# A change to a kernel

A Trainium2 kernel in raw Bass. Each change is traced through the code before it is run; then its result is given, and at the end why.

## The inputs

From the reference program:

~~~python
kernel_name = 'mk_gnn_resnorm_d4_gnn_r32_69cb88'
~~~

The reference program's inputs, by name, type and shape:

~~~text
x: float32 [3125, 128]
src: int32 [103125]
dst: int32 [103125]
edge_weight: float32 [103125]
L0_gnn_weight: float32 [128, 128]
L0_gnn_b: float32 [128]
L1_gnn_W: float32 [128, 128]
L1_gnn_att_src: float32 [4, 32]
L1_gnn_att_dst: float32 [4, 32]
L1_gnn_gat_bias: float32 [128]
L1_gnn_skip_W: float32 [128, 128]
L1_gnn_skip_b: float32 [128]
L1_gnn_ln_g: float32 [128]
L1_gnn_ln_b: float32 [128]
L2_gnn_Wq: float32 [128, 128]
L2_gnn_Wk: float32 [128, 128]
L2_gnn_Wv: float32 [128, 128]
L2_gnn_Wo: float32 [128, 128]
L3_gnn_w1_l: float32 [128, 256]
L3_gnn_w1_r: float32 [128, 256]
L3_gnn_b1: float32 [256]
L3_gnn_w2_l: float32 [256, 128]
L3_gnn_w2_r: float32 [256, 128]
L3_gnn_b2: float32 [128]
~~~

## The kernel

This version passes the check below. Parts that the changes do not touch are left out, as marked.

~~~python
from contextlib import ExitStack
import concourse.bass as bass
from concourse import mybir
F32 = mybir.dt.float32
BF16 = mybir.dt.bfloat16
I32 = mybir.dt.int32
I16 = mybir.dt.int16
ALU = mybir.AluOpType
ACT = mybir.ActivationFunctionType
AX_X = mybir.AxisListType.X
P = 128
N = 3125
D = 128
E = 103125
NT = -(-N // P)
NP = NT * P
REST = N - (NT - 1) * P
BANK = 512
CW = 400
NCW = NP // CW
HALF = NP // 2
HB = NCW // 2
UN = 5
HEADS = 4
PAIR = 64
C = D // HEADS
NCH = -(-E // P)
ECT = -(-NCH // P)
# ... lines 29 to 31 left out
WD = 3
# ... lines 33 to 35 left out
LW = 8
LAPS = 4 * (NP // (4 * WD * LW))
ROWS = LAPS * LW * WD
WT = -(-(LAPS * LW + 1) // P)
# ... lines 40 to 42 left out
RING = 2
# ... lines 44 to 46 left out
ROUNDING = 1.5 * 2 ** 23
BIG = 1.0e30
# ... lines 49 to 54 stand in the diff
        self.x = ins["x"]
        self.src = ins["src"]
        self.dst = ins["dst"]
# ... lines 58 to 63 left out
        self.L1_gnn_gat_bias = ins["L1_gnn_gat_bias"]
        self.L1_gnn_skip_W = ins["L1_gnn_skip_W"]
        self.L1_gnn_skip_b = ins["L1_gnn_skip_b"]
        self.L1_gnn_ln_g = ins["L1_gnn_ln_g"]
        self.L1_gnn_ln_b = ins["L1_gnn_ln_b"]
        self.L2_gnn_Wq = ins["L2_gnn_Wq"]
        self.L2_gnn_Wk = ins["L2_gnn_Wk"]
# ... lines 71 to 78 left out
class NormBuffers:
    def __init__(self, sb, layer):
        self.s6 = sb(f"{layer}_ln_s6", [P, NT, 6])
        self.mean = sb(f"{layer}_ln_mean", [P, NT])
        self.dif = sb(f"{layer}_ln_dif", [P, NT])
        self.var = sb(f"{layer}_ln_var", [P, NT])
        self.root = sb(f"{layer}_ln_root", [P, NT])
def edge_tables(nc, k):
    with ExitStack() as ctx:
        def sb(name, shape, dt=F32):
            return ctx.enter_context(nc.sbuf_tensor(name, shape, dt))
        def sem(name):
            return ctx.enter_context(nc.semaphore(name))
# ... lines 92 to 95 left out
        pair = sb("pair", [P, ECT, P, 2])
# ... lines 97 to 117 left out
        own = sb("own", [P, WT, 2 * P])
# ... lines 119 to 125 left out
        end = sb("end", [P, WT])
        crowd = sb("crowd", [P, WT])
        first = sb("first", [P, WT])
        more = sb("more", [P, WT])
        past = sb("past", [P, WT])
        before = sb("before", [P, WT])
        nought = sb("nought", [P, 2 * (NP - ROWS) * NP // P])
        ps = ctx.enter_context(nc.psum_tensor("ps_tab", [P, 8, BANK], F32))
# ... lines 134 to 141 left out
        block = ctx.enter_context(nc.Block())
# ... lines 143 to 219 left out
            def step(ins):
                count[0] += 1
                ins.then_inc(dve_done, 1)
                dve.wait_ge(dve_done, count[0])
# ... lines 224 to 367 left out
        def sb(name, shape, dt=F32):
            return ctx.enter_context(nc.sbuf_tensor(name, shape, dt))
        def sem(name):
            return ctx.enter_context(nc.semaphore(name))
# ... lines 372 to 375 left out
        ps = ctx.enter_context(nc.psum_tensor("bm_ps", [P, 8, BANK], F32))
        used, lows, made, copied, redo_step, redo_made, redo_used, redo_copied, redo_stored = map(
            sem, ("bm_used", "bm_lows", "bm_made", "bm_copied", "bm_redo_step", "bm_redo_made", "bm_redo_used",
                  "bm_redo_copied", "bm_redo_stored"))
        stored = [[sem(f"bm_stored{s}{h}") for h in range(2)] for s in range(2)]
        block = ctx.enter_context(nc.Block())
# ... lines 382 to 517 left out
def tile_columns(t, width=D, per_bank=4):
    return t // per_bank, (t % per_bank) * width
def flat(ps, columns=NP):
    return ps[:, :, :].rearrange("p b c -> p (b c)")[:, 0:columns]
def tiles_of(ps):
    return flat(ps).rearrange("p (t d) -> p t d", d=D)
def project(pe, ps, left, weights):
    for t in range(NT):
        b, c = tile_columns(t)
        for n, (lt, w) in enumerate(zip(left, weights)):
            last = pe.matmul(ps[:, b, c:c + D], lt[:, t * P:(t + 1) * P], w, start=n == 0, stop=True,
                             skip_group_check=n > 0)
    return last
def turn(pe, ps, nodes, ident):
    for t in range(NT):
        b, c = tile_columns(t)
        last = pe.transpose(ps[:, b, c:c + P], nodes[:, t, :], ident)
    return last
# ... lines 536 to 538 left out
        last = pe.transpose(ps[:, b, c:c + P], feats[:, t * P:(t + 1) * P], ident)
# ... lines 540 to 543 left out
class Chain:
    def __init__(self, eng, sem):
        self.eng, self.sem, self.n = eng, sem, 0
    def step(self, ins):
        self.n += 1
        ins.then_inc(self.sem, 1)
        self.eng.wait_ge(self.sem, self.n)
def normalise(dve, ch, b, src, dst, var_ready, root_ready, n):
    for t in range(NT):
        last = dve.bn_stats(b.s6[:, t, :], src[:, t, :])
# ... lines 554 to 565 left out
    wide = [P, SPLIT, D]
    src, dst = src[:, 0:SPLIT], dst[:, 0:SPLIT]
# ... lines 568 to 570 left out
def normalise_rest(act, b, src, dst, var_ready, root_ready, n):
    act.wait_ge(var_ready, 2 * n - 1)
    act.activation(b.root[:], b.var[:], ACT.Sqrt).then_inc(root_ready, 1)
    act.wait_ge(var_ready, 2 * n)
    for t in range(SPLIT, NT):
        last = act.activation(dst[:, t], src[:, t], ACT.Identity, scale=b.root[:, t:t + 1], bias=b.mean[:, t:t + 1])
    last.then_inc(root_ready, 1)
def load_rows(sp, tile, matrix, t):
    return sp.dma_start(tile.rearrange("p (t h l) -> p t h l", t=1, l=SL), matrix[:, bass.ds(t, 1)])
# ... lines 580 to 590 left out
def mean_over_edges(nc, k, name, nodes, out_t, inv_deg, load_inv):
    with ExitStack() as ctx:
        def sem(what):
            return ctx.enter_context(nc.semaphore(f"{name}_{what}"))
        ring = ctx.enter_context(nc.sbuf_tensor(f"{name}_ring", [P, UN, NP], F32))
        left = ctx.enter_context(nc.sbuf_tensor(f"{name}_left", [P, UN, D], F32))
        counts = ctx.enter_context(nc.sbuf_tensor(f"{name}_counts", [P, UN, NP], BF16))
        parts = ctx.enter_context(nc.sbuf_tensor(f"{name}_parts", [P, UN, PARTS, D], BF16))
        ps = ctx.enter_context(nc.psum_tensor(f"{name}_ps", [P, 8, BANK], F32))
        loaded = [sem(f"loaded{u}") for u in range(UN)]
# ... lines 601 to 604 left out
        block = ctx.enter_context(nc.Block())
# ... lines 606 to 612 left out
        def _(sp):
            load_tiles(sp, k.count_sr, ring, used, loaded)
            if load_inv:
                sp.dma_start(inv_deg[:], k.inv_deg_d.partition_broadcast(P)).then_inc(inv_in, 16)
        @block.gpsimd
        def _(pool):
            with pool.Fori(0, NT // UN) as lap:
                for u in range(UN):
# ... lines 621 to 624 left out
                    own = ring[:, u, bass.ds(t * P, P)]
# ... lines 626 to 650 left out
        def _(dve):
            def few():
                with dve.Fori(0, NT // UN) as lap:
                    for u in range(UN):
# ... lines 655 to 664 left out
                        dve.tensor_copy(counts[:, u, :], ring[:, u, :]).then_inc(rounded, 1)
# ... lines 666 to 668 left out
            dve.wait_ge(used, UN + NT)
            if load_inv:
# ... lines 671 to 677 stand in the diff
        def sem(name):
            return ctx.enter_context(nc.semaphore(name))
        TWO = 2
        WIDE = TWO * P
        SUPERS = -(-NT // TWO)
        LAST = SUPERS - 1
# ... lines 684 to 690 left out
        GROUPS = ((0, 12), (12, 20), (20, 25))
        PLACES = (((0, 0, 3), (1, 3, 3), (2, 6, 3), (7, 9, 3)), ((0, 12, 3), (1, 15, 3), (2, 18, 2)),
# ... lines 693 to 699 stand in the diff
        count_t = sb("gr_count_t", [P, NT, WIDE])
        r = sb("gr_r", [P, TWO, NP])
        wide_watt = sb("gr_wide_watt", [P, HEADS, P])
        e_flat = e[:].rearrange("p t c -> p (t c)")
        XT = e_flat[:, 0:NP]
        HT = e_flat[:, NP:2 * NP]
        agg = r[:, 0, :]
        T = r[:, 1, :].rearrange("p (t d) -> p t d", d=D)
        left = e_flat[:, 0:UN * D].rearrange("p (u d) -> p u d", d=D)
# ... lines 709 to 716 left out
        eps = sb("gr_eps", [P, 1])
        norm = NormBuffers(sb, "gcn")
# ... lines 719 to 724 left out
        node = sb("gr_node", [P, TWO, TWO * (C + 1)])
        ps = ctx.enter_context(nc.psum_tensor("gr_ps", [P, 8, BANK], F32))
        spread, rows_made, rows_kept = map(sem, ("gr_spread", "gr_rows_made", "gr_rows_kept"))
        gcn_in = [sem(f"gr_gcn_in{u}") for u in range(UN)]
        (weights_in, gcn_left, gcn_used, sums_by_act, sums_by_dve, layered, rectified, turned_h, normed, var_ready,
         root_ready, x_ready, x_turned, xt_out, headed, heads_out, watt_step, padded) = map(
            sem, ("gr_weights_in", "gr_gcn_left", "gr_gcn_used", "gr_sums_by_act", "gr_sums_by_dve", "gr_layered",
                  "gr_rectified", "gr_turned_h", "gr_normed", "gr_var", "gr_root", "gr_x_ready", "gr_x_turned",
                  "gr_xt_out", "gr_headed", "gr_heads_out", "gr_watt_step", "gr_padded"))
        loaded = [sem(f"gr_loaded{j}") for j in range(TWO)]
        (set_up, looped, masked, bests, small, ranged, turned, raised, weighed, summed, drained, joined, kept, turned_n,
         taken_n, stored, held, opened, levelled,
         held_sp) = map(
            sem, ("gr_set_up", "gr_looped", "gr_masked", "gr_bests", "gr_small", "gr_ranged", "gr_turned", "gr_raised",
# ... lines 739 to 744 stand in the diff
        def need(eng, what, value):
            if not isinstance(value, int) or value > 0:
                eng.wait_ge(what, value)
        def is_super(g, which):
            return isinstance(g, int) and g == which
        def width(g):
            return 1 if is_super(g, LAST) else TWO
# ... lines 752 to 763 left out
        def counts_done(g):
            return g * 5 + (2 * width(g) + 1)
        @block.sync
        def _(sp):
# ... lines 768 to 780 stand in the diff
                    for j in range(width(g + 1)):
                        load(g + 1, j)
# ... lines 783 to 790 stand in the diff
            for s, a in ((0, k.L1_gnn_att_src), (1, k.L1_gnn_att_dst)):
                sp.dma_start(att[:, s].rearrange("p h c -> p (h c)"), a.rearrange("h c -> (h c)").partition_broadcast(P)
                             ).then_inc(weights_in, 16)
            with sp.Fori(0, NT // UN) as lap:
# ... lines 795 to 807 stand in the diff
            pool.memset(eps[:], EPS_LN).then_inc(set_up, 1)
            pool.memset(heads[:], 1.0).then_inc(set_up, 1)
            with pool.Fori(0, NT // UN) as lap:
                for u in range(UN):
                    t = lap * UN + u
                    pool.wait_ge(gcn_used, t + 1)
                    pool.tensor_copy(left[:, u, :].unsqueeze(1), k.X[:, bass.ds(t, 1), :]).then_inc(gcn_left, 1)
            def super_tile(g):
                for j in range(width(g)):
                    pool.wait_ge(loaded[j], g * 16 + 16)
                    own = count[:, j, bass.ds((g * TWO + j) * P, P)]
# ... lines 819 to 828 left out
        def _(pe):
# ... lines 830 to 850 left out
            def turn_x(n):
                pe.wait_ge(x_ready, n + 1)
                for t in range(*GROUPS[n]):
                    b, c = tile_columns(t)
                    last = pe.transpose(ps[:, b, c:c + P], k.X[:, t, :], k.ident[:])
                last.then_inc(x_turned, 1)
# ... lines 857 to 997 left out
        def _(act):
# ... lines 999 to 1009 left out
            def take_counts(g, part):
# ... lines 1011 to 1016 left out
                for j in range(w if part < 2 else 1):
                    act.wait_ge(turned_n, g * 5 + (part * w + j + 1))
# ... lines 1019 to 1022 left out
                    else:
                        act.activation(count_t[:, 2 * CUT, 0:w * P], ps[:, 0, 0:w * P], ACT.Copy).then_inc(taken_n, 1)
            def drain(g, h):
                act.wait_ge(summed, g * HEADS + (h + 1))
                act.activation(out_t[:], ps[:, 7, 0:P], ACT.Copy).then_inc(drained, 1)
# ... lines 1028 to 1035 stand in the diff
                    before = h > 0 or not is_super(g, 0)
                    for i in range(PIECES):
                        power(g, h, i)
# ... lines 1039 to 1058 left out
            def deviate(n):
                tiles = slice(*GROUPS[n])
                act.wait_ge(var_ready, n + 1)
                act.activation(norm.root[:, tiles], norm.var[:, tiles], ACT.Sqrt, scale=1.0 / D, bias=eps[:]
                               ).then_inc(root_ready, 1)
            def take_x(n):
                first, end = GROUPS[n]
                act.wait_ge(x_turned, n + 1)
                act.activation(XT[:, first * P:end * P], flat(ps)[:, first * P:end * P], ACT.Copy).then_inc(xt_out, 1)
            def take_heads(n):
                act.wait_ge(headed, n + 1)
                for b, first, tiles in PLACES[n]:
                    own = slice(first, first + tiles)
# ... lines 1072 to 1111 left out
        def _(dve):
# ... lines 1113 to 1212 left out
            steps = Chain(dve, normed)
# ... lines 1214 to 1239 left out
            best(0, 1, 0)
            best(0, 1, 1)
# ... lines 1242 to 1345 stand in the diff
        def sem(name):
            return ctx.enter_context(nc.semaphore(name))
        RING = 4
        PIECES = ((4, 0, 4), (5, 4, 4), (6, 8, 4), (4, 12, 4), (5, 16, 4), (6, 20, 4), (4, 24, 1))
# ... lines 1350 to 1372 stand in the diff
                step(t, t % RING, t // RING)
        def exists(t, by):
# ... lines 1375 to 1401 stand in the diff
                halves = 1 if (first + n) * P <= HALF else 2
                pe.wait_ge(weighed, t * 2 + (2 * RING + halves))
# ... lines 1404 to 1407 left out
                last.then_inc(turned, 1)
# ... lines 1409 to 1418 left out
            def step(t, u, lap):
# ... lines 1420 to 1427 left out
                if exists(t, 2):
                    score(t + 2, u + 2, 0)
# ... lines 1430 to 1447 stand in the diff
                    half = p[:, u % 2, s * HALF:(s + 1) * HALF]
                    act.activation(half, half, ACT.Exp, scale=-1.0, bias=low[:, u % 2]).then_inc(raised, 1)
            def take(t, i):
                bank, first, n = PIECES[i]
                act.wait_ge(turned, t * NPIECE + (2 * NPIECE + i + 1))
                act.activation(pt[:, i, 0:n * P], ps[:, bank, 0:n * P], ACT.Copy).then_inc(taken, 1)
            def step(t, u, lap):
                for i in range(3):
                    take(t, i)
                if exists(t, 2):
                    mask(t + 2, (u + 2) % RING, lap + (u + 2) // RING)
                if exists(t, 1):
# ... lines 1460 to 1467 stand in the diff
        def _(dve):
# ... lines 1469 to 1474 stand in the diff
                if s == 0:
                    hold(dve, turned, t * NPIECE + NPIECE, held)
                dve.tensor_tensor_reduce(
                    out=p[:, u % 2, s * HALF:(s + 1) * HALF].rearrange("p (b c) -> p b c", c=CW), in0=ps[:, 0:HB, 0:CW],
                    in1=closed[:, u % 2, s * HALF:(s + 1) * HALF].rearrange("p (b c) -> p b c", c=CW),
                    scale=1.0, scalar=3.0e38, op0=ALU.add, op1=ALU.min, accum_out=low_u[:, u % 2, s:s + 1]
                    ).then_inc(bounds, 1)
            def bound(t, u):
                dve.wait_ge(bounds, t * 2 + 4)
                dve.tensor_tensor(low[:, u % 2], low_u[:, u % 2, 0:1], low_u[:, u % 2, 1:2], ALU.min
                                  ).then_inc(bounded, 1)
# ... lines 1486 to 1492 stand in the diff
                dve.wait_ge(weighed, t * 2 + (2 * RING + 2))
                dve.tensor_copy(z[:, bass.ds(t, 1), :], z_u[:, u % 2].unsqueeze(1))
# ... lines 1495 to 1501 stand in the diff
                    bound(t + 1, u + 1)
                    weigh(t + 1, u + 1, 0)
                    weigh(t + 1, u + 1, 1)
                if exists(t, 2):
                    lowest(t + 2, u + 2, 0)
# ... lines 1507 to 1512 stand in the diff
            bound(0, 0)
            weigh(0, 0, 0)
# ... lines 1515 to 1518 left out
            dve.wait_ge(kept, NT + 1)
def finish_attention(nc, k, acc_t, z, deg):
    with ExitStack() as ctx:
        def sb(name, shape, dt=F32):
            return ctx.enter_context(nc.sbuf_tensor(name, shape, dt))
        def sem(name):
            return ctx.enter_context(nc.semaphore(name))
# ... lines 1526 to 1529 left out
        inv = sb("fa_inv", [P, NT])
# ... lines 1531 to 1533 left out
        T = sb("fa_t", [P, NT, D])
        b = NormBuffers(sb, "att")
        ps = ctx.enter_context(nc.psum_tensor("fa_ps", [P, 8, BANK], F32))
        loaded, joined, copied, projected, chain, var_ready, root_ready, x_ready, x_turned = map(
# ... lines 1538 to 1541 left out
        block = ctx.enter_context(nc.Block())
        @block.sync
        def _(sp):
            sp.dma_start(wv[:], k.L2_gnn_Wv).then_inc(loaded, 16)
            sp.dma_start(wo[:], k.L2_gnn_Wo).then_inc(loaded, 16)
            sp.wait_ge(deg_copied, 1)
            sp.dma_start(k.inv_deg_d.rearrange("(t p) -> t p", p=P), inv_t[:]).then_inc(stored, 16)
            sp.wait_ge(stored, 16)
# ... lines 1550 to 1563 left out
        def _(act):
            for n, joint in enumerate((wv_t, wvo)):
                act.wait_ge(joined, n + 1)
                act.activation(joint[:], ps[:, n, 0:D], ACT.Copy).then_inc(copied, 1)
            normalise_rest(act, b, T, k.X, var_ready, root_ready, 1)
            act.wait_ge(x_turned, 1)
            act.activation(k.XT[:, 0:NP], flat(ps), ACT.Copy)
        @block.vector
        def _(dve):
            ch = Chain(dve, chain)
# ... lines 1574 to 1592 left out
        def sb(name, shape, dt=F32):
            return ctx.enter_context(nc.sbuf_tensor(name, shape, dt))
        def sem(name):
            return ctx.enter_context(nc.semaphore(name))
# ... lines 1597 to 1603 left out
        ps = ctx.enter_context(nc.psum_tensor("sh_ps", [P, 8, BANK], F32))
        loaded, made, hid, y_made, y_out, own_made = map(
            sem, ("sh_loaded", "sh_made", "sh_hid", "sh_y_made", "sh_y_out", "sh_own_made"))
        block = ctx.enter_context(nc.Block())
# ... lines 1608 to 1637 left out
        def _(dve):
            dve.wait_ge(y_made, 1)
            dve.tensor_copy(Y[:], tiles_of(ps)).then_inc(y_out, 1)
# ... lines 1641 to 1649 left out
def finish_sage(nc, k, agg, own_t):
    with ExitStack() as ctx:
        def sb(name, shape, dt=F32):
            return ctx.enter_context(nc.sbuf_tensor(name, shape, dt))
        def sem(name):
            return ctx.enter_context(nc.semaphore(name))
        T = sb("fs_t", [P, NT, D])
        b = NormBuffers(sb, "sage")
        ps = ctx.enter_context(nc.psum_tensor("fs_ps", [P, 8, BANK], F32))
        chain, z_ready, gated, turned, var_ready, root_ready, x_ready, stored = map(
            sem, ("fs_chain", "fs_z", "fs_gated", "fs_turned", "fs_var", "fs_root", "fs_x", "fs_stored"))
        block = ctx.enter_context(nc.Block())
        @block.vector
        def _(dve):
            ch = Chain(dve, chain)
            dve.tensor_tensor(agg[:], agg[:], own_t[:], ALU.add).then_inc(z_ready, 1)
            dve.wait_ge(turned, 1)
            ch.step(dve.tensor_tensor(T[:], tiles_of(ps), k.X[:], ALU.add))
            normalise(dve, ch, b, T[:], T[:], var_ready, root_ready, 1)
            dve.sem_inc(x_ready, 1)
        @block.scalar
        def _(act):
            act.wait_ge(z_ready, 1)
            act.activation(agg[:], agg[:], ACT.Sigmoid).then_inc(gated, 1)
            normalise_rest(act, b, T, T, var_ready, root_ready, 1)
        @block.tensor
        def _(pe):
            pe.wait_ge(gated, 1)
            turn_back(pe, ps, agg, k.ident[:]).then_inc(turned, 1)
        @block.sync
        def _(sp):
            sp.wait_ge(x_ready, 1)
            sp.dma_start(k.out[0:(NT - 1) * P, :].rearrange("(t p) d -> p t d", p=P), T[:, 0:NT - 1, :]
                         ).then_inc(stored, 16)
            sp.dma_start(k.out[(NT - 1) * P:N, :], T[0:REST, NT - 1, :]).then_inc(stored, 16)
            sp.wait_ge(stored, 32)
def clear_semaphores(nc):
    free = nc.free_semaphores
    assert len(free) == max(free) - min(free) + 1
    with nc.Block() as block:
        @block.gpsimd
        def _(pool):
            pool.sem_clear(range(min(free), max(free) + 1))
def program(nc, ins, out):
    k = Kernel(ins, out)
    def dram(name, shape, dt=F32):
        return nc.dram_tensor(name, shape, dt, kind="Internal").ap()
    k.pairs_d = dram("edge_pairs", (2 * NCH * P,))
    adj = dram("adjacency", (2 * NP * NP,))
    k.adj_w = adj[0:2 * ROWS * NP].rearrange("(w p c) -> p w c", p=KEYS, c=2 * SL)
    k.adj_rest = adj[2 * ROWS * NP:2 * NP * NP].rearrange("(p c) -> p c", p=P)
    by_part = adj.rearrange("(t p h v l) -> v p t h l", p=P, h=HI, v=2, l=SL)
# ... lines 1702 to 1708 stand in the diff
            return ctx.enter_context(nc.sbuf_tensor(name, shape, dt))
        k.X = sb("X", [P, NT, D])
        k.ident = sb("ident", [P, P])
        k.zeros = sb("zeros", [P, CW], BF16)
        with ExitStack() as edges:
            def esb(name, shape, dt=F32):
                return edges.enter_context(nc.sbuf_tensor(name, shape, dt))
            k.chunk_in = [ctx.enter_context(nc.semaphore(f"chunk_in{b}")) for b in range(BATCHES)]
            k.own_in = [ctx.enter_context(nc.semaphore(f"own_in{b}")) for b in range(BATCHES)]
# ... lines 1718 to 1725 left out
            k.low_grid = esb("low_grid", [P, SL, 2], I16)
            edge_tables(nc, k)
# ... lines 1728 to 1748 stand in the diff
            finish_sage(nc, k, agg, own_t)
_INS = ["x", "src", "dst", "edge_weight", "L0_gnn_weight", "L0_gnn_b", "L1_gnn_W", "L1_gnn_att_src",
        "L1_gnn_att_dst", "L1_gnn_gat_bias", "L1_gnn_skip_W", "L1_gnn_skip_b", "L1_gnn_ln_g", "L1_gnn_ln_b",
# ... lines 1752 to 1768 left out
~~~

## The check

Each version is built for the chip and then run in the instruction-level simulator with its race detector on. The run must end, and the outputs must be finite and agree with the reference within bounds. A version can fail by a data race, a semaphore race, a deadlock, NaN or inf, wrong values, a read of memory that it has not written, or a refusal by the build. The simulator fills memory that was never written with NaN and refuses most reads of bytes that still belong to an earlier tile. The race detector takes semaphore waits and drains, with what follows from them, as order. Queue order serves between TensorE's matmuls and transposes, except in the row-tile case below; on another engine it does not order a compute instruction's write after an earlier compute instruction's read, whatever the distance. It also counts as data races, when nothing orders them, two engines on one PSUM bank and 32-partition quadrant, reads included; two matmuls from different row tiles of one tiling mode into one bank and quadrant; and two Pool instructions in which different Q7 cores both read or both write the same 16 partitions, the cores being counted from each operand's start partition. A wait on an engine's compute instruction covers its earlier compute instructions. Most reads of SBUF or PSUM bytes last written under another tensor's name are refused, padding included.

## Change 1, to the kernel above

~~~diff
--- before.py
+++ after.py
@@ -49,6 +49,7 @@
 EXACT = 256
 EPS_LN = 1e-5
 SPLIT = 14
+FULL_NODES = (NT - 1) * (C + 1)
 class Kernel:
     def __init__(self, ins, out):
         self.out = out
@@ -671,7 +672,7 @@
                 dve.wait_ge(inv_in, 16)
             dve.tensor_tensor(out_t[:].rearrange("p (b c) -> p b c", c=CW), ps[:, :, 0:CW],
                               inv_deg[:].rearrange("p (b c) -> p b c", c=CW), ALU.mult)
-def gcn_gat_rows(nc, k, heads, cols, e):
+def gcn_gat_rows(nc, k, heads, cols, e, count):
     with ExitStack() as ctx:
         def sb(name, shape, dt=F32):
             return ctx.enter_context(nc.sbuf_tensor(name, shape, dt))
@@ -693,7 +694,6 @@
                   ((4, 20, 3), (5, 23, 2)))
         PER_BANK = BANK // P
         TURNS = NT // PER_BANK + 1
-        count = sb("gr_count", [P, TWO, NP])
         closed = sb("gr_closed", [P, TWO, NP], BF16)
         big = sb("gr_big", [P, 1])
         src_rows = sb("gr_src_rows", [P, HEADS, NP])
@@ -739,6 +739,7 @@
                   "gr_weighed", "gr_summed", "gr_drained", "gr_joined", "gr_kept", "gr_turned_n", "gr_taken_n",
                   "gr_stored", "gr_held", "gr_opened", "gr_levelled", "gr_held_sp"))
         node_stored = [sem(f"gr_node_stored{i}") for i in range(TWO)]
+        nodes_in, next_in = sem("gr_nodes_in"), sem("gr_next_in")
         block = ctx.enter_context(nc.Block())
         counts_out = k.count_sr.rearrange("(b p) c -> p b c", p=P)
         both = k.ident[0:ROWS, :].rearrange("p (q c) -> p q c", c=PAIR)[:, :, 0:C + 1]
@@ -768,13 +769,18 @@
             def load(g, j):
                 load_rows(sp, count[:, j, :], k.count_rs, g * TWO + j).then_inc(loaded[j], 16)
             def store_node(g, h):
-                n = width(g) * (C + 1)
+                n = TWO * (C + 1)
                 hold(sp, kept, g * HEADS + (h + 1), held_sp)
                 sp.dma_start(k.node_d[:, h, bass.ds(g * (TWO * (C + 1)), n)], node[:, h % TWO, 0:n]
                              ).then_inc(node_stored[h % TWO], 16)
             def super_tile(g):
                 if not is_super(g, 0):
                     store_node(g - 1, HEADS - 1)
+                if is_super(g, LAST):
+                    for i in range(TWO):
+                        sp.wait_ge(node_stored[i], LAST * TWO * 16)
+                    sp.dma_start(count[:, 1, 0:HEADS * FULL_NODES].rearrange("p (h c) -> p h c", h=HEADS), k.node_d
+                                 ).then_inc(nodes_in, 16)
                 hold(sp, turned_n, counts_done(g), held_sp)
                 hold(sp, masked, g * TWO + width(g), held_sp)
                 if not is_super(g, LAST):
@@ -783,8 +789,9 @@
                 hold(sp, taken_n, counts_done(g), held_sp)
                 w = width(g) * P
                 sp.dma_start(counts_out[:, :, bass.ds(g * WIDE, w)], count_t[:, :, 0:w]).then_inc(stored, 16)
-                for h in range(HEADS - 1):
-                    store_node(g, h)
+                if not is_super(g, LAST):
+                    for h in range(HEADS - 1):
+                        store_node(g, h)
             sp.dma_start(gcn_w[:], k.L0_gnn_weight).then_inc(weights_in, 16)
             sp.dma_start(gcn_bias[:], k.L0_gnn_b.rearrange("(p a) -> p a", a=1)).then_inc(weights_in, 16)
             sp.dma_start(mixing[:, 0:D], k.L1_gnn_W).then_inc(weights_in, 16)
@@ -795,13 +802,16 @@
                 for u in range(UN):
                     sp.wait_ge(gcn_used, lap * UN + (u + 1))
                     load_rows(sp, ring[u], k.weight_rs, lap * UN + u).then_inc(gcn_in[u], 16)
+            sp.dma_start(k.skip_w[:], k.L1_gnn_skip_W).then_inc(next_in, 16)
+            for n, v in enumerate((k.L1_gnn_gat_bias, k.L1_gnn_skip_b, k.L1_gnn_ln_g, k.L1_gnn_ln_b)):
+                sp.dma_start(k.vecs[:, n], v.partition_broadcast(P)).then_inc(next_in, 16)
+            for n, v in enumerate((k.L2_gnn_Wq, k.L2_gnn_Wk)):
+                sp.dma_start(k.wqk[:, n], v).then_inc(next_in, 16)
             load(0, 0)
             load(0, 1)
             each_super(sp, super_tile)
-            store_node(LAST, HEADS - 1)
             sp.wait_ge(stored, SUPERS * 16)
-            for i in range(TWO):
-                sp.wait_ge(node_stored[i], SUPERS * TWO * 16)
+            sp.wait_ge(nodes_in, 16)
         @block.gpsimd
         def _(pool):
             pool.memset(big[:], BIG).then_inc(set_up, 1)
@@ -1028,8 +1038,12 @@
             def keep(g, h):
                 w = width(g)
                 act.wait_ge(joined, g * HEADS + (h + 1))
-                need(act, node_stored[h % TWO], (g * TWO + h // TWO) * 16)
-                act.activation(node[:, h % TWO, 0:w * (C + 1)], ps[:, 6, 0:w * (C + 1)], ACT.Copy).then_inc(kept, 1)
+                if is_super(g, LAST):
+                    place = k.last_node[:, h, :]
+                else:
+                    need(act, node_stored[h % TWO], (g * TWO + h // TWO) * 16)
+                    place = node[:, h % TWO, :]
+                act.activation(place, ps[:, 6, 0:w * (C + 1)], ACT.Copy).then_inc(kept, 1)
             def super_tile(g):
                 for h in range(HEADS):
                     g0, h0 = (g, h - 1) if h else (g - 1, HEADS - 1)
@@ -1242,104 +1256,12 @@
             level(0, 0)
             each_super(dve, super_tile)
             weigh_rest(LAST, HEADS - 1)
-def finish_gat(nc, k):
-    with ExitStack() as ctx:
-        def sb(name, shape, dt=F32):
-            return ctx.enter_context(nc.sbuf_tensor(name, shape, dt))
-        def sem(name):
-            return ctx.enter_context(nc.semaphore(name))
-        XT = sb("fg_xt", [P, NP])
-        node = sb("fg_node", [P, HEADS, NT, C + 1])
-        inv = sb("fg_inv", [P, HEADS * NT])
-        T = sb("fg_t", [P, NT, D])
-        x_b = sb("fg_x_b", [P, NT, D])
-        w = sb("fg_w", [D, D])
-        vecs = sb("fg_vecs", [P, 4, D])
-        b = NormBuffers(sb, "gat")
-        ps = ctx.enter_context(nc.psum_tensor("fg_ps", [P, 8, BANK], F32))
-        loaded, turned, copied, projected, chain, var_ready, root_ready = map(
-            sem, ("fg_loaded", "fg_turned", "fg_copied", "fg_projected", "fg_chain", "fg_var", "fg_root"))
-        block = ctx.enter_context(nc.Block())
-        @block.sync
-        def _(sp):
-            sp.dma_start(node[:].rearrange("p h t c -> p h (t c)"), k.node_d).then_inc(loaded, 16)
-            sp.dma_start(w[:], k.L1_gnn_skip_W).then_inc(loaded, 16)
-            for n, v in enumerate((k.L1_gnn_gat_bias, k.L1_gnn_skip_b, k.L1_gnn_ln_g, k.L1_gnn_ln_b)):
-                sp.dma_start(vecs[:, n], v.partition_broadcast(P)).then_inc(loaded, 16)
-        @block.tensor
-        def _(pe):
-            turn(pe, ps, k.X, k.ident[:]).then_inc(turned, 1)
-            pe.wait_ge(copied, 1)
-            pe.wait_ge(loaded, 96)
-            project(pe, ps, [XT], [w[:]]).then_inc(projected, 1)
-        @block.scalar
-        def _(act):
-            act.wait_ge(turned, 1)
-            act.activation(XT[:], flat(ps), ACT.Copy).then_inc(copied, 1)
-            normalise_rest(act, b, T, T, var_ready, root_ready, 1)
-            normalise_rest(act, b, T, k.X, var_ready, root_ready, 2)
-        @block.vector
-        def _(dve):
-            ch = Chain(dve, chain)
-            wide = [P, NT, D]
-            dve.wait_ge(loaded, 96)
-            ch.step(dve.tensor_tensor(vecs[:, 0], vecs[:, 0], vecs[:, 1], ALU.add))
-            ch.step(dve.tensor_tensor(x_b[:], k.X[:], vecs[:, 3].unsqueeze(1).to_broadcast(wide), ALU.add))
-            by_head = node[:].rearrange("p h t c -> p (h t) c")
-            ch.step(dve.tensor_scalar(inv[:], by_head[:, :, C], 1e-16, None, ALU.add))
-            ch.step(dve.reciprocal(inv[:], inv[:]))
-            for h in range(HEADS):
-                ch.step(dve.tensor_tensor(T[:, :, h * C:(h + 1) * C], node[:, h, :, 0:C],
-                                          inv[:, h * NT:(h + 1) * NT].unsqueeze(2).to_broadcast([P, NT, C]), ALU.mult))
-            ch.step(dve.tensor_tensor(T[:], T[:], vecs[:, 0].unsqueeze(1).to_broadcast(wide), ALU.add))
-            dve.wait_ge(projected, 1)
-            ch.step(dve.tensor_tensor(T[:], T[:], tiles_of(ps), ALU.add))
-            normalise(dve, ch, b, T[:], T[:], var_ready, root_ready, 1)
-            ch.step(dve.tensor_tensor(T[:], T[:], vecs[:, 2].unsqueeze(1).to_broadcast(wide), ALU.mult))
-            ch.step(dve.tensor_tensor(T[:], T[:], x_b[:], ALU.add))
-            normalise(dve, ch, b, T[:], k.X[:], var_ready, root_ready, 2)
-def attention_project(nc, k, QN, KT):
-    with ExitStack() as ctx:
-        wq = ctx.enter_context(nc.sbuf_tensor("ap_wq", [D, D], F32))
-        wk = ctx.enter_context(nc.sbuf_tensor("ap_wk", [D, D], F32))
-        ps = ctx.enter_context(nc.psum_tensor("ap_ps", [P, 8, BANK], F32))
-        loaded = ctx.enter_context(nc.semaphore("ap_loaded"))
-        turned = ctx.enter_context(nc.semaphore("ap_turned"))
-        flipped = ctx.enter_context(nc.semaphore("ap_flipped"))
-        made = ctx.enter_context(nc.semaphore("ap_made"))
-        copied = ctx.enter_context(nc.semaphore("ap_copied"))
-        block = ctx.enter_context(nc.Block())
-        @block.sync
-        def _(sp):
-            sp.dma_start(wq[:], k.L2_gnn_Wq).then_inc(loaded, 16)
-            sp.dma_start(wk[:], k.L2_gnn_Wk).then_inc(loaded, 16)
-        @block.tensor
-        def _(pe):
-            turn(pe, ps, k.X, k.ident[:]).then_inc(turned, 1)
-            pe.wait_ge(flipped, 2)
-            pe.wait_ge(loaded, 32)
-            for n, w in enumerate((wq, wk)):
-                for b in range(NCW):
-                    if n:
-                        pe.wait_ge(copied, b + 1)
-                    pe.matmul(ps[:, b, 0:CW], w[:], k.XT[:, b * CW:(b + 1) * CW], start=True, stop=True
-                              ).then_inc(made, 1)
-        @block.scalar
-        def _(act):
-            act.wait_ge(turned, 1)
-            act.activation(k.XT[:, 0:4 * BANK], flat(ps)[:, 0:4 * BANK], ACT.Copy).then_inc(flipped, 1)
-            for b in range(NCW):
-                act.wait_ge(made, b + 1)
-                act.activation(QN[:, b * CW:(b + 1) * CW], ps[:, b, 0:CW], ACT.Copy, scale=-float(D) ** -0.5
-                               ).then_inc(copied, 1)
-        @block.vector
-        def _(dve):
-            dve.wait_ge(turned, 1)
-            dve.tensor_copy(k.XT[:, 4 * BANK:NP], flat(ps)[:, 4 * BANK:NP]).then_inc(flipped, 1)
-            for b in range(NCW):
-                dve.wait_ge(made, NCW + b + 1)
-                dve.tensor_copy(KT[:, b * CW:(b + 1) * CW], ps[:, b, 0:CW])
-def attend_rows(nc, k, QN, KT, acc_t, z, deg):
+            dve.wait_ge(next_in, 7 * 16)
+            dve.wait_ge(turned_n, counts_done(LAST))
+            dve.wait_ge(masked, LAST * TWO + 1)
+            dve.tensor_tensor(count[:, 0].rearrange("p (t d) -> p t d", d=D), k.X[:],
+                              k.vecs[:, 3].unsqueeze(1).to_broadcast([P, NT, D]), ALU.add)
+def attend_rows(nc, k, acc_t, z, deg, pair):
     with ExitStack() as ctx:
         def sb(name, shape, dt=F32):
             return ctx.enter_context(nc.sbuf_tensor(name, shape, dt))
@@ -1350,23 +1272,41 @@
         NPIECE = len(PIECES)
         FREE_AT = (0, 0, 0, 1, 2, 3, 4)
         LAPS = NT // RING - 1
-        counts = sb("ar_counts", [P, RING, NP])
+        GROUPS = ((0, 12), (12, 20), (20, 25))
+        CHUNKS = ((0, 1, 2), (3, 4, 5), (6, 7))
+        CHUNK_BANK = (0, 1, 2, 3, 4, 7, 5, 6)
+        QN = sb("ar_qn", [P, NP])
+        more = sb("ar_counts", [P, RING - 2, NP])
+        counts = [more[:, 0], more[:, 1], pair[:, 0], pair[:, 1]]
         left = sb("ar_left", [P, RING, P])
         closed = sb("ar_closed", [P, 2, NP], BF16)
         big = sb("ar_big", [P, 1])
+        eps = sb("ar_eps", [P, 1])
         p = sb("ar_p", [P, 2, NP])
         low_u = sb("ar_low_u", [P, 2, 2])
         low = sb("ar_low", [P, 2, 1])
         z_u = sb("ar_z_u", [P, 2, 2])
         pt = sb("ar_pt", [P, NPIECE, BANK])
+        wqk_t = sb("ar_wqk_t", [D, 2, D])
+        joint = sb("ar_joint", [D, D])
+        inv = sb("ar_inv", [P, HEADS, NT])
+        norm = NormBuffers(sb, "gat")
+        T = p[:, 0].rearrange("p (t d) -> p t d", d=D)
+        x_b = pair[:, 0].rearrange("p (t d) -> p t d", d=D)
+        node = pair[:, 1, 0:HEADS * FULL_NODES].rearrange("p (h t c) -> p h t c", h=HEADS, c=C + 1)
         ps = ctx.enter_context(nc.psum_tensor("ar_ps", [P, 8, BANK], F32))
         loaded = [sem(f"ar_loaded{u}") for u in range(RING)]
         (big_set, left_ready, masked, scored, bounds, bounded, raised, weighed, turned, taken, summed, kept,
          held) = map(sem, ("ar_big_set", "ar_left_ready", "ar_masked", "ar_scored", "ar_bounds", "ar_bounded",
                            "ar_raised", "ar_weighed", "ar_turned", "ar_taken", "ar_summed", "ar_kept", "ar_held"))
+        (w_turned, w_out, joined, joint_out, old_turned, old_out, projected, chain, nodes_used, x_b_used, var_ready,
+         root_ready, mean_ready, centred, x_ready, x_turned, xt_out, query_made, query_out) = map(
+            sem, ("ar_w_turned", "ar_w_out", "ar_joined", "ar_joint_out", "ar_old_turned", "ar_old_out", "ar_projected",
+                  "ar_chain", "ar_nodes_used", "ar_x_b_used", "ar_var", "ar_root", "ar_mean", "ar_centred", "ar_x_ready",
+                  "ar_x_turned", "ar_xt_out", "ar_query_made", "ar_query_out"))
         block = ctx.enter_context(nc.Block())
-        def each_tile_of(eng, step):
-            with eng.Fori(0, LAPS) as lap:
+        def each_tile_of(eng, step, first=0):
+            with eng.Fori(first, LAPS) as lap:
                 for u in range(RING):
                     step(lap * RING + u, u, lap)
             for t in range(LAPS * RING, NT):
@@ -1375,27 +1315,66 @@
             return not isinstance(t, int) or t + by < NT
         @block.sync
         def _(sp):
-            def load(t, u, lap):
-                sp.wait_ge(weighed, t * 2 + 2)
-                load_rows(sp, counts[:, u, :], k.count_rs, t).then_inc(loaded[u], 16)
-            each_tile_of(sp, load)
+            def load(t, u):
+                load_rows(sp, counts[u], k.count_rs, t).then_inc(loaded[u], 16)
+            load(0, 0)
+            load(1, 1)
+            sp.wait_ge(nodes_used, 1)
+            load(3, 3)
+            sp.wait_ge(x_b_used, len(GROUPS))
+            load(2, 2)
+            with sp.Fori(0, LAPS) as lap:
+                for u in range(RING):
+                    t = lap * RING + u
+                    sp.wait_ge(weighed, t * 2 + (2 * RING + 2))
+                    load(t + RING, u)
+            for t in range(LAPS * RING, NT - RING):
+                sp.wait_ge(weighed, t * 2 + (2 * RING + 2))
+                load(t + RING, t % RING)
         @block.gpsimd
         def _(pool):
             pool.memset(big[:], BIG).then_inc(big_set, 1)
+            pool.memset(eps[:], EPS_LN).then_inc(big_set, 1)
             def copy(t, u, lap):
                 pool.wait_ge(scored, t * 2 + 2)
                 pool.tensor_copy(left[:, u, :], QN[:, bass.ds(t * P, P)]).then_inc(left_ready, 1)
-            each_tile_of(pool, copy)
+            for t in range(RING):
+                pool.wait_ge(query_out, min(NCW, -(-(t + 1) * P // CW)))
+                copy(t, t, 0)
+            pool.wait_ge(query_out, NCW)
+            each_tile_of(pool, copy, 1)
         @block.tensor
         def _(pe):
             pe.sem_inc(scored, 2 * RING)
             pe.sem_inc(turned, 2 * NPIECE)
+            def turn_old(n):
+                for t in range(*GROUPS[n]):
+                    b, c = tile_columns(t)
+                    last = pe.transpose(ps[:, b, c:c + P], k.X[:, t, :], k.ident[:])
+                last.then_inc(old_turned, 1)
+            def skip(n):
+                pe.wait_ge(old_out, n + 1)
+                for t in range(*GROUPS[n]):
+                    b, c = tile_columns(t)
+                    last = pe.matmul(ps[:, b, c:c + D], k.XT[:, t * P:(t + 1) * P], k.skip_w[:], start=True, stop=True)
+                last.then_inc(projected, 1)
+            def turn_x(n):
+                pe.wait_ge(x_ready, n + 1)
+                for t in range(*GROUPS[n]):
+                    b, c = tile_columns(t)
+                    last = pe.transpose(ps[:, b, c:c + P], k.X[:, t, :], k.ident[:])
+                last.then_inc(x_turned, 1)
+            def queries(n):
+                pe.wait_ge(xt_out, n + 1)
+                for b in CHUNKS[n]:
+                    pe.matmul(ps[:, CHUNK_BANK[b], 0:CW], joint[:], k.XT[:, b * CW:(b + 1) * CW], start=True, stop=True
+                              ).then_inc(query_made, 1)
             def score(t, u, s):
                 pe.wait_ge(left_ready, t + 1)
                 pe.wait_ge(bounds, t * 2 + (s + 2))
                 for b in range(HB):
                     cols = slice(s * HALF + b * CW, s * HALF + (b + 1) * CW)
-                    last = pe.matmul(ps[:, b, 0:CW], left[:, u % RING, :], KT[:, cols], start=True, stop=True)
+                    last = pe.matmul(ps[:, b, 0:CW], left[:, u % RING, :], k.XT[:, cols], start=True, stop=True)
                 last.then_inc(scored, 1)
             def turn_piece(t, u, i):
                 bank, first, n = PIECES[i]
@@ -1430,18 +1409,35 @@
                 turn_piece(t, u, 6)
                 for i in range(3, NPIECE):
                     gather(t, i)
+            for n in range(2):
+                last = pe.transpose(ps[:, 7, n * D:(n + 1) * D], k.wqk[:, n], k.ident[:])
+            last.then_inc(w_turned, 1)
+            for n in range(len(GROUPS)):
+                turn_old(n)
+            pe.wait_ge(w_out, 1)
+            pe.matmul(ps[:, 7, 2 * D:3 * D], wqk_t[:, 0], wqk_t[:, 1], start=True, stop=True).then_inc(joined, 1)
+            for n in range(len(GROUPS)):
+                skip(n)
+            pe.wait_ge(joint_out, 1)
+            turn_x(0)
+            queries(0)
+            turn_x(1)
+            queries(1)
+            pe.wait_ge(query_out, 5)
             score(0, 0, 0)
+            turn_x(2)
+            queries(2)
             score(0, 0, 1)
             score(1, 1, 0)
+            pe.wait_ge(query_out, NCW)
             each_tile_of(pe, step)
         @block.scalar
         def _(act):
             act.sem_inc(taken, NPIECE)
-            act.wait_ge(big_set, 1)
             def mask(t, u, lap):
                 act.wait_ge(loaded[u], lap * 16 + 16)
                 act.wait_ge(bounds, t * 2 + 1)
-                act.activation(closed[:, u % 2], counts[:, u, :], ACT.Relu, scale=-BIG, bias=big[:]).then_inc(masked, 1)
+                act.activation(closed[:, u % 2], counts[u], ACT.Relu, scale=-BIG, bias=big[:]).then_inc(masked, 1)
             def raise_halves(t, u):
                 act.wait_ge(bounded, t + 1)
                 for s in range(2):
@@ -1460,8 +1456,49 @@
                     raise_halves(t + 1, u + 1)
                 for i in range(3, NPIECE):
                     take(t, i)
+            def take_turned(n, turned_by, out):
+                first, end = GROUPS[n]
+                act.wait_ge(turned_by, n + 1)
+                act.activation(k.XT[:, first * P:end * P], flat(ps)[:, first * P:end * P], ACT.Copy).then_inc(out, 1)
+            def deviate(layer, n):
+                tiles = slice(*GROUPS[n])
+                act.wait_ge(var_ready, layer * len(GROUPS) + n + 1)
+                act.activation(norm.root[:, tiles], norm.var[:, tiles], ACT.Sqrt, scale=1.0 / D, bias=eps[:]
+                               ).then_inc(root_ready, 1)
+            def normalise_tiles(layer, n, dst, ready):
+                act.wait_ge(mean_ready, layer * len(GROUPS) + n + 1)
+                for t in range(*GROUPS[n]):
+                    last = act.activation(dst[:, t], T[:, t], ACT.Identity, scale=norm.root[:, t:t + 1],
+                                          bias=norm.mean[:, t:t + 1])
+                last.then_inc(ready, 1)
+            def take_queries(n):
+                for b in CHUNKS[n]:
+                    act.wait_ge(query_made, b + 1)
+                    act.activation(QN[:, b * CW:(b + 1) * CW], ps[:, CHUNK_BANK[b], 0:CW], ACT.Copy).then_inc(query_out, 1)
+            act.wait_ge(big_set, 2)
+            act.activation(low[:, 0], eps[:], ACT.Sqrt)
+            act.wait_ge(w_turned, 1)
+            act.activation(wqk_t[:].rearrange("p n d -> p (n d)"), ps[:, 7, 0:2 * D], ACT.Copy).then_inc(w_out, 1)
+            for n in range(len(GROUPS)):
+                take_turned(n, old_turned, old_out)
+            act.wait_ge(joined, 1)
+            act.activation(joint[:], ps[:, 7, 2 * D:3 * D], ACT.Copy, scale=-float(D) ** -0.5).then_inc(joint_out, 1)
             mask(0, 0, 0)
+            for n in range(len(GROUPS)):
+                deviate(0, n)
+                normalise_tiles(0, n, T, centred)
             mask(1, 1, 0)
+            deviate(1, 0)
+            normalise_tiles(1, 0, k.X, x_ready)
+            take_turned(0, x_turned, xt_out)
+            deviate(1, 1)
+            take_queries(0)
+            take_turned(1, x_turned, xt_out)
+            deviate(1, 2)
+            take_queries(1)
+            take_turned(2, x_turned, xt_out)
+            act.activation(low[:, 0], eps[:], ACT.Exp)
+            take_queries(2)
             raise_halves(0, 0)
             each_tile_of(act, step)
         @block.vector
@@ -1469,6 +1506,56 @@
             dve.sem_inc(bounds, 2)
             dve.sem_inc(weighed, 2 * RING)
             dve.sem_inc(kept, 1)
+            steps = Chain(dve, chain)
+            def begin_sums():
+                steps.step(dve.tensor_tensor(k.vecs[:, 0], k.vecs[:, 0], k.vecs[:, 1], ALU.add))
+                dve.tensor_scalar(inv[:, :, 0:NT - 1], node[:, :, :, C], 1e-16, None, ALU.add)
+                steps.step(dve.tensor_scalar(inv[:, :, NT - 1:NT], k.last_node[:, :, C:C + 1], 1e-16, None, ALU.add))
+                steps.step(dve.reciprocal(inv[:], inv[:]))
+                for h in range(HEADS):
+                    last = dve.tensor_tensor(T[:, 0:NT - 1, h * C:(h + 1) * C], node[:, h, :, 0:C],
+                                             inv[:, h, 0:NT - 1].unsqueeze(2).to_broadcast([P, NT - 1, C]), ALU.mult)
+                last.then_inc(nodes_used, 1)
+                steps.step(dve.tensor_tensor(T[:, NT - 1].rearrange("p (h c) -> p h c", c=C), k.last_node[:, :, 0:C],
+                                             inv[:, :, NT - 1:NT].to_broadcast([P, HEADS, C]), ALU.mult))
+                steps.step(dve.tensor_tensor(T, T, k.vecs[:, 0].unsqueeze(1).to_broadcast([P, NT, D]), ALU.add))
+            def add_skip(n):
+                own = slice(*GROUPS[n])
+                dve.wait_ge(projected, n + 1)
+                steps.step(dve.tensor_tensor(T[:, own], T[:, own], tiles_of(ps)[:, own], ALU.add))
+            def measure_norm(n):
+                first, end = GROUPS[n]
+                own = slice(first, end)
+                for t in range(first, end):
+                    last = dve.bn_stats(norm.s6[:, t, :], T[:, t, :])
+                steps.step(last)
+                dve.tensor_tensor(norm.mean[:, own], norm.s6[:, own, 1], norm.s6[:, own, 4], ALU.add)
+                dve.tensor_tensor(norm.dif[:, own], norm.s6[:, own, 1], norm.s6[:, own, 4], ALU.subtract)
+                steps.step(dve.tensor_tensor(norm.var[:, own], norm.s6[:, own, 2], norm.s6[:, own, 5], ALU.add))
+                steps.step(dve.scalar_tensor_tensor(norm.dif[:, own], norm.dif[:, own], D / 4.0, norm.dif[:, own], ALU.mult,
+                                                    ALU.mult))
+                dve.tensor_tensor(norm.var[:, own], norm.var[:, own], norm.dif[:, own], ALU.add).then_inc(var_ready, 1)
+            def centre(layer, n):
+                own = slice(*GROUPS[n])
+                dve.wait_ge(root_ready, layer * len(GROUPS) + n + 1)
+                steps.step(dve.reciprocal(norm.root[:, own], norm.root[:, own]))
+                dve.scalar_tensor_tensor(norm.mean[:, own], norm.mean[:, own], -0.5, norm.root[:, own], ALU.mult, ALU.mult
+                                         ).then_inc(mean_ready, 1)
+            def gain(n):
+                own = slice(*GROUPS[n])
+                wide = [P, GROUPS[n][1] - GROUPS[n][0], D]
+                dve.wait_ge(centred, n + 1)
+                steps.step(dve.tensor_tensor(T[:, own], T[:, own], k.vecs[:, 2].unsqueeze(1).to_broadcast(wide), ALU.mult))
+                steps.step(dve.tensor_tensor(T[:, own], T[:, own], x_b[:, own], ALU.add))
+                dve.sem_inc(x_b_used, 1)
+            def finish_norm(n):
+                first, end = GROUPS[n]
+                dve.wait_ge(mean_ready, len(GROUPS) + n + 1)
+                dve.wait_ge(x_ready, n)
+                for t in range(first, end):
+                    last = dve.tensor_scalar(k.X[:, t, :], T[:, t, :], norm.root[:, t:t + 1], norm.mean[:, t:t + 1],
+                                             ALU.mult, ALU.add)
+                last.then_inc(x_ready, 1)
             def lowest(t, u, s):
                 hold(dve, masked, t + 1, held)
                 hold(dve, scored, t * 2 + (2 * RING + s + 1), held)
@@ -1486,7 +1573,7 @@
             def weigh(t, u, s):
                 dve.wait_ge(raised, t * 2 + (s + 1))
                 half = slice(s * HALF, (s + 1) * HALF)
-                dve.tensor_tensor_reduce(out=p[:, u % 2, half], in0=p[:, u % 2, half], in1=counts[:, u % RING, half],
+                dve.tensor_tensor_reduce(out=p[:, u % 2, half], in0=p[:, u % 2, half], in1=counts[u % RING][:, half],
                                          scale=1.0, scalar=0.0, op0=ALU.mult, op1=ALU.add,
                                          accum_out=z_u[:, u % 2, s:s + 1]).then_inc(weighed, 1)
             def keep(t, u):
@@ -1495,7 +1582,7 @@
                 dve.wait_ge(summed, t + 1)
                 dve.tensor_copy(acc_t[:, bass.ds(t * P, P)], ps[:, 7, 0:P]).then_inc(kept, 1)
             def measure(t, u):
-                dve.tensor_reduce(deg[:, bass.ds(t, 1)], counts[:, u % RING, :], AX_X, ALU.add)
+                dve.tensor_reduce(deg[:, bass.ds(t, 1)], counts[u % RING], AX_X, ALU.add)
             def step(t, u, lap):
                 if exists(t, 1):
                     lowest(t + 1, u + 1, 1)
@@ -1507,6 +1594,27 @@
                 keep(t, u)
                 if exists(t, 2):
                     measure(t + 2, u + 2)
+            begin_sums()
+            add_skip(0)
+            measure_norm(0)
+            add_skip(1)
+            centre(0, 0)
+            measure_norm(1)
+            add_skip(2)
+            centre(0, 1)
+            measure_norm(2)
+            centre(0, 2)
+            gain(0)
+            measure_norm(0)
+            gain(1)
+            centre(1, 0)
+            measure_norm(1)
+            gain(2)
+            centre(1, 1)
+            finish_norm(1)
+            measure_norm(2)
+            centre(1, 2)
+            finish_norm(2)
             lowest(0, 0, 0)
             measure(0, 0)
             lowest(0, 0, 1)
@@ -1702,7 +1810,7 @@
     k.count_rs = by_part[0]
     k.weight_rs = by_part[1]
     k.count_sr = dram("count_by_source", (NP, NP))
-    k.node_d = dram("gat_node_sums", (P, HEADS, NT * (C + 1)))
+    k.node_d = dram("gat_node_sums", (P, HEADS, FULL_NODES))
     k.inv_deg_d = dram("inv_deg_d", (NP,))
     with ExitStack() as ctx:
         def sb(name, shape, dt=F32):
@@ -1728,21 +1836,23 @@
             build_matrices(nc, k)
         deg = sb("deg", [P, NT])
         k.many = sb("many", [1, 1], I32)
+        k.skip_w = sb("skip_w", [D, D])
+        k.vecs = sb("vecs", [P, 4, D])
+        k.wqk = sb("wqk", [D, 2, D])
+        k.last_node = sb("last_node", [P, HEADS, C + 1])
+        pair = sb("count_pair", [P, 2, NP])
         with (nc.sbuf_tensor("heads", [P, HEADS, NT, C + 1], F32) as heads,
               nc.sbuf_tensor("att_cols", [P, 3 * HEADS, NT], F32) as cols,
               nc.sbuf_tensor("exponentials", [P, NT, 2 * P], F32) as e):
-            gcn_gat_rows(nc, k, heads, cols, e)
-        finish_gat(nc, k)
+            gcn_gat_rows(nc, k, heads, cols, e, pair)
+        clear_semaphores(nc)
         k.XT = sb("XT", [P, NP])
-        clear_semaphores(nc)
-        with (nc.sbuf_tensor("QN", [P, NP], F32) as QN, nc.sbuf_tensor("KT", [P, NP], F32) as KT,
-              nc.sbuf_tensor("acc_t", [P, NP], F32) as acc_t, nc.sbuf_tensor("att_z", [P, NT, 2], F32) as z):
-            attention_project(nc, k, QN, KT)
-            attend_rows(nc, k, QN, KT, acc_t, z, deg)
+        with nc.sbuf_tensor("acc_t", [P, NP], F32) as acc_t, nc.sbuf_tensor("att_z", [P, NT, 2], F32) as z:
+            attend_rows(nc, k, acc_t, z, deg, pair)
             finish_attention(nc, k, acc_t, z, deg)
         clear_semaphores(nc)
-        with (nc.sbuf_tensor("inv_deg", [P, NP], F32) as inv_deg, nc.sbuf_tensor("Y", [P, NT, D], F32) as Y,
-              nc.sbuf_tensor("own_t", [P, NP], F32) as own_t, nc.sbuf_tensor("agg3", [P, NP], F32) as agg):
+        inv_deg, own_t = pair[:, 0], pair[:, 1]
+        with nc.sbuf_tensor("Y", [P, NT, D], F32) as Y, nc.sbuf_tensor("agg3", [P, NP], F32) as agg:
             mean_over_edges(nc, k, "sage1", k.X, agg, inv_deg, load_inv=True)
             sage_hidden(nc, k, agg, Y, own_t)
             mean_over_edges(nc, k, "sage2", Y, agg, inv_deg, load_inv=False)
~~~

### Trace

1. Hunks in order.
   - `FULL_NODES` = 24*33 = 792.
   - `gcn_gat_rows` takes `count` (the new tensor `count_pair`). It gains `nodes_in` and `next_in`.
   - SP stores only full supers' node sums. At `LAST` it reads `node_d` back into `count[:, 1]`.
   - SP preloads `skip_w`, `vecs` and `wqk`.
   - `keep` sends the last super to `k.last_node`.
   - `finish_gat` and `attention_project` go. DVE ends the GCN/GAT block by writing X + ln_b into `count[:, 0]`.
   - `attend_rows` gains `QN`, split `counts`, `T` on `p[:, 0]`, `x_b` and `node` on `pair`, 19 semaphores and a startup on all engines.
   - `program` changes `node_d`, the persistent tensors, the clear, and `inv_deg`/`own_t` as halves of `pair`.

2. Does the read-back of the node sums see complete data? NT = 25, so SUPERS = 13 and LAST = 12. Supers 0..11 store four heads each, two per parity: 12*2*16 = 384 per semaphore. The wait is `LAST * TWO * 16` = 384, after `store_node(g - 1, HEADS - 1)`. The last store starts at 11*66 and ends at 792, the new width. The destination takes 4*792 = 3168 of 3200 columns. All stores have landed before the read is issued.

3. Is `count[:, 1]` still in use then? SP's super 11 held on `turned_n` and on `masked` >= 24 before `load(12, 0)`, and the last super has width 1. The same holds therefore precede the write to slot 1. Could SP's early wait starve others? `keep(11, 3)` depends on loads and stores issued in super 11 or before, as far as printed. No cycle appears there.

4. `keep(12, h)` copies 33 columns of bank 6 into `last_node[:, h, :]`, 33 wide; other supers copy 66 into 66. `next_in` gets 1+4+2 = 7 increments of 16, matching `7 * 16`. The final DVE write to `count[:, 0]` waits for `turned_n` 63 and `masked` 25, the last super's transposes and mask. The Pool lines on `own` are partly left out. SP's reload of the same slot rests on the same two semaphores.

5. Space. In `attend_rows` the persistent tensors are about 56.7 KB, `acc_t`/`z` 13.0 KB and the function's own about 96.2 KB, near 166 KB together. That is well below the roughly 208 KiB the Trainium skill gives in its SBUF page. The GCN/GAT block grows by 4112 bytes; several of its tensors are left out, so its total cannot be formed.

6. Startup of `attend_rows`, PE. Two transposes of `wqk` go to bank 7, then `turn_old` fills banks 0-2, 3-4, 5-6. `joined` waits `w_out`, and `skip(n)` waits `old_out` n+1, so ScalarE has left the group's banks. The algebra: lhsT = Wq^T and rhs = Wk^T give Wq Wk^T. `joint.T @ XT` is then the transpose of X Wq Wk^T, and scoring against `k.XT` equals the old negated, scaled q·k. Values agree.

7. `turn_x` and `queries` banks: chunks 0-2 use banks 0-2 (columns to 1200 of 1536 ready), chunks 3-5 use banks 3, 4, 7 (to 2400 of 2560), and chunks 6-7 use banks 5, 6. `score(0, 0, 0)` writes banks 0-3 after `pe.wait_ge(query_out, 5)`, which covers chunks 0-4. No bank is shared unordered.

8. DVE startup. `begin_sums` reads `node` from `count_pair`, the name it was written under, then raises `nodes_used`. `add_skip` waits `projected`. `measure_norm` for layer 1 follows `gain`, which waits `centred`, so ScalarE has finished with the old mean and root. `x_ready` rises 1, 2, 3, with each DVE increment behind a wait on the previous value. The loads of slots 3 and 2 wait `nodes_used` and three `x_b_used`. These orders hold.

9. ScalarE startup order: the weight copies, `take_turned` three times, `joint`, `mask(0, 0, 0)`, then `deviate(0, n)` and `normalise_tiles(0, n, ...)` for n = 0..2, `mask(1, 1, 0)`, `deviate(1, 0)`, and so on. Which waits does each mask carry? `mask` has `act.wait_ge(loaded[u], lap * 16 + 16)` and `act.wait_ge(bounds, t * 2 + 1)`. For t = 0 the second is 1. For t = 1 it is 3.

10. What is `bounds` at that point? `dve.sem_inc(bounds, 2)` makes it 2, so `mask(0)` passes. The only other printed increment is `.then_inc(bounds, 1)` in `lowest`. DVE calls `lowest(0, 0, 0)` only after the whole new sequence ending in `finish_norm(2)`. Before that comes `centre(1, 0)`, which waits `root_ready` >= 1*3+0+1 = 4.

11. Who raises `root_ready` to 4? `deviate(0, 0..2)` give 3, and the fourth comes from `deviate(1, 0)`, which ScalarE issues after `mask(1, 1, 0)`. So ScalarE waits for `bounds` 3, DVE waits for `root_ready` 4, and neither moves. Could some other engine break the ring? PE's sem_incs touch `scored` and `turned`; Pool and SP name no `bounds`. Even if DVE got further, `lowest(0, 0, 0)` needs `scored` 9, hence `score(0, 0, 0)`, hence `query_out` 5, which ScalarE also produces after this mask.

12. Is the value 3 perhaps a misreading? `score(0, 0, 1)` waits `bounds` 0+(1+2) = 3 and `bound(0)` waits 4, consistent with 2 at the start plus one per half. The mask wait of 3 therefore really demands `lowest(0, 0, 0)`. In the old startup the first score needed nothing from ScalarE after its masks, since `attention_project` was a finished block. The fused startup makes it circular.

13. The rest: PE would sit in `turn_x(0)` on `x_ready` 1, Pool before `copy` on `query_out` 1, and SP past its early loads on `weighed`. `pair[:, 0]` and `pair[:, 1]` later serve as `inv_deg` and `own_t` under one name, both rewritten before use.

14. Weighing. No race was found in the stretch before the stop. The hidden GCN/GAT space total is the only competitor that would come earlier, and it grows by about 4 KB. The stall between `mask(1, 1, 0)` and `centre(1, 0)` is met on every schedule. The forecast is a deadlock in `attend_rows`.

Verdict before the run: it deadlocks (chance of passing: 4 in 100).

### Result

The version deadlocked.

~~~text
DeadlockException: Deadlock detected!
simulate(): machine quiescent with 64 timeline(s) still parked — deadlock:
  core 0 I-5804: parked on SemWait { wait: SyncWait { sync_type: semaphore, id: 225, ant_name: Some("ar_x_b_used"), wait_mode: sem_ge_imm, wait_value: Some(3), wait_reg: None }, receive_overhead_ns: 0 }
  core 0 I-5875: parked on SemWait { wait: SyncWait { sync_type: semaphore, id: 234, ant_name: Some("ar_query_out"), wait_mode: sem_ge_imm, wait_value: Some(1), wait_reg: None }, receive_overhead_ns: 8 }
  core 0 I-6023: parked on SemWait { wait: SyncWait { sync_type: semaphore, id: 230, ant_name: Some("ar_x_ready"), wait_mode: sem_ge_imm, wait_value: Some(1), wait_reg: None }, receive_overhead_ns: 29 }
~~~

## Trying a fix

Step 11 found it: `ar_x_b_used` 3, `ar_query_out` 1 and `ar_x_ready` 1 are its waiting outskirts. `mask(1, 1, 0)` must follow the work enabling `lowest(0, 0, 0)`, keeping its wait. Separately, the Exp warm-up's write to `low[:, 0]` is unordered with `bound(0, 0)`; it belongs before `take_turned(2, ...)`.

~~~diff
--- before.py
+++ after.py
@@ -1488,5 +1488,4 @@
                 deviate(0, n)
                 normalise_tiles(0, n, T, centred)
-            mask(1, 1, 0)
             deviate(1, 0)
             normalise_tiles(1, 0, k.X, x_ready)
@@ -1497,7 +1496,8 @@
             deviate(1, 2)
             take_queries(1)
+            act.activation(low[:, 0], eps[:], ACT.Exp)
             take_turned(2, x_turned, xt_out)
-            act.activation(low[:, 0], eps[:], ACT.Exp)
             take_queries(2)
+            mask(1, 1, 0)
             raise_halves(0, 0)
             each_tile_of(act, step)
~~~

ScalarE now gives `root_ready` 4 to 6 and all of `query_out` before it asks for `bounds` 3, so `lowest(0, 0, 0)` can run; `lowest(1, 1, 0)` alone needs the second mask. The Exp write precedes `xt_out` 3, which leads through `queries(2)` and `score(0, 0, 1)` to `bound(0, 0)`. Counts and space stay as they were. The risk is a fault in later or left-out code that the deadlock hid. Chance of passing: 84 in 100.

The patched version passed the check.

The run confirms that the version with both moves passes; neither was tested alone, and the chip was not tried. The patch cures the ring and keeps the fused startup. After `take_queries(1)` was an earlier place outside the ring. The forecast's "`lowest(1, 1, 0)` alone needs the second mask" is false: `lowest(1, 1, 1)` also holds on `masked` 2.

## Why change 1 failed

The rule comes from the code: each engine waits in its own program order, so a wait must not stand ahead of work on the same engine that its increment depends on. Before the change `attention_project` was complete before `attend_rows`, and the first score needed nothing that ScalarE issued after its masks.

The write to `low` falls under another rule: two engines' writes to one place need a chain of waits. The old startup had no such warm-up write. On a chip the ring would hang too, since the semaphore values cannot be reached (not run).

The trace in hindsight. Steps 10 and 11 decided it, and they hold. Step 13 is false in "SP past its early loads on `weighed`": SP still waits on `x_b_used` 3 before `load(2, 2)`, with the count at 2, since two `gain` calls have run. Its remark that both halves are "rewritten before use" rests on left-out lines for `own_t`. The space doubt on the GCN/GAT block is settled, since the build finished. The trace missed that the Exp write of `low[:, 0]`, past the stop, has no order with the write in `bound(0, 0)`. The patched version orders the two; the check never reached that pair in the failing version, and no run tested it alone.

To carry over. When finished blocks are fused into another block's startup, list each engine's new program order and check every inherited wait, those of the first trips included, for an increment that now lies behind that same engine's later work.
